# A change to a kernel

A Trainium2 kernel in raw Bass. Each change is traced through the code before it is run; then its result is given, and at the end why.

## The inputs

The reference program's inputs, by name, type and shape:

~~~text
L0_attn_hidden_states: float32 [4, 1024, 256]
L0_attn_ln_weight: float32 [256]
L0_attn_in_proj_w: float32 [1216, 256]
L0_attn_conv_w: float32 [640, 4]
L0_attn_conv_b: float32 [640]
L0_attn_dt_bias: float32 [64]
L0_attn_A_log: float32 [64]
L0_attn_D: float32 [64]
L0_attn_norm_weight: float32 [512]
L0_attn_out_proj_w: float32 [256, 512]
L0_ffn_gate_w: float32 [64, 256]
L0_ffn_experts_w1: float32 [64, 176, 256]
L0_ffn_experts_w2: float32 [64, 256, 176]
L0_ffn_shared_gate_up: float32 [704, 256]
L0_ffn_shared_down: float32 [256, 352]
~~~

## The kernel

This version passes the check below. Parts that the changes do not touch are left out, as marked.

~~~python
import numpy as np
import concourse.bass as bass
from concourse import mybir
from contextlib import ExitStack, contextmanager
F32 = mybir.dt.float32
ALU = mybir.AluOpType
ACT = mybir.ActivationFunctionType
B, T, H = 4, 1024, 256
CI, NS, NH, P = 512, 64, 64, 8
TAPS, CH = 4, 32
EPS = 1e-5
TILE = 128
NT = B * T // TILE
HALF = TILE // 2
# ... lines 15 to 18 left out
CT = TILE // CH
HQ = 4
HG = NH // HQ
GT = 4
NG = NT // GT
NE, EI, TOPK = 64, 176, 6
EK = EI // 2
SI = 2 * EI
SB = -(-SI // 128)
REGION = B * T
ROW = H + 3 * TOPK
PAGE = GT * TILE
PAGES = NE + B * T * TOPK // PAGE
FILL = PAGES * PAGE // (4 * NT)
# ... lines 33 to 36 left out
LEAD = 4
SLOTS = 8
def done(n, back=0):
    return n + 1 + LEAD - back
def wait_alone(eng, sem, value, passed):
    eng.wait_ge(sem, value)
    eng.sem_inc(passed, 1)
@contextmanager
def loop_semaphores(nc, names):
    with ExitStack() as ctx:
        sems = {name: ctx.enter_context(nc.semaphore(name)) for name in names.split()}
        with nc.Block() as block:
            @block.vector
            def _(dve):
                for s in sems.values():
                    dve.sem_inc(s, LEAD)
        yield sems
        with nc.Block() as block:
            @block.vector
# ... lines 56 to 64 stand in the diff
    NQ = NT // QT
    W = QT * NH
# ... lines 67 to 73 stand in the diff
        s = {name: once("p1_" + name) for name in names.split()}
        x_loaded = [once(f"p1_x_loaded{q}") for q in range(X)]
        xin = sb("p1_x", [128, X, GT, H])
        xl = sb("p1_xl", [128, 2, GT, H])
# ... lines 78 to 90 stand in the diff
        def group(a, g):
            return a[:, g * GT:(g + 1) * GT]
        @block.sync
        def _(sp):
            def load(g):
                if g >= X:
                    sp.wait_ge(s["normed"], g - X + 1)
                sp.dma_start(xin[:, g % X], group(x_tiles, g)).then_inc(x_loaded[g % X], 16)
            for g in range(X):
                load(g)
            for name in late:
                sp.dma_start(c[name][:], src[name]).then_inc(s["late_loaded"], 16)
            for g in range(X, NG):
# ... lines 104 to 111 stand in the diff
                q = g % 2
                dve.wait_ge(x_loaded[g % X], 16 * (g // X + 1))
                if g >= 2:
                    dve.wait_ge(s["normed"], g - 1)
                for t in range(GT):
                    last = nc.vector.bn_stats(st[:, q, t, :], xin[:, g % X, t, :])
# ... lines 118 to 126 left out
            def biases(g):
# ... lines 128 to 132 left out
                nc.vector.scalar_tensor_tensor(group(res["nbias"], g), mv[:, q, :, 0], -1.0, group(res["rstd"], g),
                                               ALU.mult, ALU.mult).then_inc(s["kept_stats"], 1)
            def add_bias(g):
                dve.wait_ge(s["dt_done"], g + 1)
                nc.vector.tensor_tensor(group(res["dt"], g), ps_dt[g % 2][:],
                                        c["dt_bias"][:, None, :].to_broadcast([128, GT, NH]),
# ... lines 139 to 142 left out
            def softplus(n):
# ... lines 144 to 153 left out
                nc.vector.scalar_tensor_tensor(res["dA"][:, n * QT:(n + 1) * QT, :], res["dt"][:, n * QT:(n + 1) * QT, :], -1.0,
                                               c["a_log"][:, None, :].to_broadcast([128, QT, NH]),
                                               ALU.mult, ALU.mult).then_inc(s["dA"], 1)
            def fold_dt(n):
                z = piece("dt", n)
                dve.wait_ge(s["exps0"], n + 1)
                nc.vector.scalar_tensor_tensor(piece("to_end", n), piece("to_end", n), 0.25, z, ALU.mult, ALU.mult)\
                    .then_inc(s["states_dt"], 1)
                dve.wait_ge(s["dA"], n + 1)
# ... lines 163 to 170 left out
                        last = nc.vector.tensor_scalar(c["w_dt"][:, k, :], c["w_dt"][:, k, :], c["ln_w"][:, k:k + 1], None,
                                                       ALU.mult)
# ... lines 173 to 191 left out
        def _(pool):
# ... lines 193 to 207 left out
            for g in range(NG):
                powers(g)
                if g == 2:
                    pool.wait_ge(s["late_loaded"], 16 * len(late))
# ... lines 212 to 215 left out
                if g >= 4:
                    b = g - 4
                    nc.gpsimd.tensor_scalar(c["w_out"][:, b, :], c["w_out"][:, b, :], c["norm_w"][:, b:b + 1], None, ALU.mult)
                    last = nc.gpsimd.tensor_scalar(kept["skip_diag"][:, b, :], c["ident"][:], c["skip"][:, b:b + 1], 0.5,
# ... lines 220 to 222 left out
        def _(act):
            def norm(g):
# ... lines 225 to 228 left out
                for t in range(GT):
                    last = nc.scalar.activation(xl[:, q, t, :], xin[:, g % X, t, :], ACT.Identity,
                                                bias=small[:, q, 3, t:t + 1], scale=small[:, q, 2, t:t + 1])
                last.then_inc(s["normed"], 1)
            def keep_xT(g):
                for k in range(KH):
                    act.wait_ge(s["turned"], KH * g + k + 1)
                    nc.scalar.activation(group(res["tokT"], g)[:, :, k, :],
                                         ps_turn[(KH * g + k) % 3][:].rearrange("p (a b) -> p a b", a=GT), ACT.Copy)                        .then_inc(s["kept_xT"], 1)
# ... lines 238 to 241 left out
                nc.scalar.activation(e[:, n], e[:, n], ACT.Exp, scale=-1.0).then_inc(s["small_exp"], 1)
            def log(n):
                act.wait_ge(s["one_more"], n + 1)
                nc.scalar.activation(lg[:, n], u[:, n], ACT.Ln).then_inc(s["log"], 1)
            def decay_exps(n):
# ... lines 247 to 257 stand in the diff
                if g < NG:
                    norm(g)
                if g == 0:
                    act.wait_ge(s["early_loaded"], 16 * len(early))
                    nc.scalar.activation(c["a_log"][:], c["a_log"][:], ACT.Exp).then_inc(s["a_exp"], 1)
                if 1 <= g < NG + 1:
# ... lines 264 to 275 left out
        def _(pe):
            def turn(g):
# ... lines 278 to 281 left out
                for k in range(KH):
# ... lines 283 to 285 left out
                    for t in range(GT):
                        last = nc.tensor.transpose(ps_turn[i % 3][:, t * TILE:(t + 1) * TILE],
                                                   xl[:, q, t, k * 128:(k + 1) * 128], c["ident"][:])
                    last.then_inc(s["turned"], 1)
            def dt(g):
# ... lines 291 to 294 left out
                for t in range(GT):
                    for k in range(KH):
                        last = nc.tensor.matmul(ps_dt[g % 2][:, t, :], res["tokT"][:, g * GT + t, k, :], c["w_dt"][:, k, :],
                                                start=(k == 0), stop=(k == KH - 1))
                last.then_inc(s["dt_done"], 1)
            def decay_sums(n):
                pe.wait_ge(s["dA"], n + 1)
                for k, name in enumerate(("later", "whole0", "whole1")):
                    i = 3 * n + k
# ... lines 304 to 317 stand in the diff
                if 1 <= g < NG + 1:
                    dt(g - 1)
                if g in (7, 8):
                    decay_sums(g - 7)
# ... lines 322 to 333 stand in the diff
            return ctx.enter_context(nc.sbuf_tensor(name, shape, F32))
        def bank(name):
            return ctx.enter_context(nc.psum_tensor(name, [128, 512], F32))
        xw = kept["xw"]
        acc = sb("acc", [128, NB, 2, HALF])
        th = sb("th", [128, NB, TILE])
        cv = sb("cv", [128, 2, NB, 2, HALF])
        gate = sb("gate", [128, 2, CI])
        gth = gate
        cx = kept["cx"]
# ... lines 344 to 355 stand in the diff
        ysq = et
        skip_diag = kept["skip_diag"]
        xin = sb("xin", [128, 2, H])
        xl = sb("xl", [128, 2, H])
        small = sb("small", [128, 2, 4])
        pa, pb, pc, pd, pg, ph = (bank(f"bank_{k}") for k in ("xbc", "bc", "out", "x", "diag", "off"))
        ring = [bank("ring0"), bank("ring1")]
        parts = (range(0, 2), range(2, NB))
        projected = [pa[:, 0:128], pa[:, 128:256], pb[:, 128:256], pb[:, 256:384], pb[:, 0:128]]
        cb = pb[:, 0:TILE].rearrange("p (b j l) -> p b j l", b=2, j=2)
        off = ph[:].rearrange("p (k b j l) -> p k b j l", k=XB, b=2, j=2)
# ... lines 367 to 380 stand in the diff
            def tokens(n):
                return [res["tokT"][:, bass.ds(n, 1), k, :].rearrange("p a b -> p (a b)") for k in range(KH)]
            def project_xbc(n, part):
                xt = tokens(n)
                pe.wait_ge(s[("gate", "cb_masked")[part]], done(n, 1))
                for b in parts[part]:
                    for k in range(KH):
                        last = nc.tensor.matmul(projected[b], c["w_xbc"][:, k, b * 128:(b + 1) * 128], xt[k],
                                                start=(k == 0), stop=(k == KH - 1))
                last.then_inc(s[("proj_x0", "proj_xbc")[part]], 1)
            def project_gate(n):
                xt = tokens(n)
                pe.wait_ge(s["tap0"], done(n))
                for b in range(XB):
                    for k in range(KH):
                        last = nc.tensor.matmul(pa[:, b * 128:(b + 1) * 128], c["w_gate"][:, k, b * 128:(b + 1) * 128],
                                                xt[k], start=(k == 0), stop=(k == KH - 1))
                last.then_inc(s["proj_gate"], 1)
            def turn(n, q):
                xbc = cv[:, q].rearrange("p a b c -> p a (b c)")
                pe.wait_ge(s["xbc"], done(n))
                nc.tensor.transpose(pb[:, 0:128], xbc[:, XB, :], c["ident"][:]).then_inc(s["turned_bc"], 1)
                pe.wait_ge(s["e_exp"], done(n, 1))
                for b in range(XB):
                    last = nc.tensor.transpose(pd[:, b * 128:(b + 1) * 128], xbc[:, b, :], c["ident"][:])
                last.then_inc(s["turned_x"], 1)
            def c_times_b(n, q):
                pe.wait_ge(s["moved_bc"], done(n))
                pe.wait_ge(s["b_kept"], done(n))
                for j in range(2):
# ... lines 411 to 431 stand in the diff
                pe.wait_ge(s["spread"], done(n))
                pe.wait_ge(s["y_both"], done(n, 1))
                if 0 in chunks:
                    for b in range(XB):
                        nc.tensor.matmul(pg[:, 128 * b:128 * b + 128], skip_diag[:, b, :], xbc[:, b, :],
                                         start=(b == 0), stop=False)
                for ch in chunks:
                    pe.wait_ge(s[f"m{ch}"], done(n))
                    for g in range(HG):
                        last = nc.tensor.matmul(pg[32 * (g % 4):32 * (g % 4) + 32,
                                                   128 * (g // 4) + CH * ch:128 * (g // 4) + CH * ch + CH],
                                                xbd[:, q, ch, g, :], m[:, q, ch, g, :], start=False,
                                                stop=(ch == CT - 1 and g >= HG - 4))
                if CT - 1 in chunks:
                    last.then_inc(s["y_diag"], 1)
            def states(n, q, j):
# ... lines 448 to 456 left out
                for b in range(2):
                    ch, rows = 2 * b + j, slice(CH * (2 * b + j), CH * (2 * b + j) + CH)
                    last = nc.tensor.matmul(ring[j][NS * b:NS * b + NS, :], bn[rows, q, :], xdec[rows, q, :],
                                            start=True, stop=True)
                last.then_inc(s[f"s{j}"], 1)
            def project_out(n, q):
                pe.wait_ge(s["y_gated"], done(n))
                pe.wait_ge(s["attn"], done(n, 1))
                for b in range(XB):
                    last = nc.tensor.matmul(pc[:, 0:H], y[:, q, b * 128:(b + 1) * 128], c["w_out"][:, b, :],
                                            start=(b == 0), stop=(b == XB - 1))
                pe.wait_ge(s["y_sq"], done(n))
                for b in range(XB):
# ... lines 470 to 483 stand in the diff
                within_chunks(n, q, (2, 3))
                if ahead > 0:
                    turn(n + 1, 1 - q)
                states(n, q, 0)
                if ahead > 0:
                    c_times_b(n + 1, 1 - q)
                if ahead > 1:
                    project_xbc(n + 2, 0)
                states(n, q, 1)
            project_xbc(0, 0)
            project_xbc(0, 1)
            project_gate(0)
# ... lines 496 to 507 stand in the diff
            def newest_tap(n, q):
                act.wait_ge(s["taps_halo"], done(n, 2))
                act.wait_ge(s["xbc"], done(n, 1))
                for blocks, ready, sem in zip(parts, ("proj_x0", "proj_xbc"), ("tap0", "tap1")):
                    act.wait_ge(s[ready], done(n))
                    for b in blocks:
                        src = projected[b].rearrange("p (a t) -> p a t", a=2)
                        nc.scalar.activation(xw[:, q, b, :, TAPS - 1:], src, ACT.Copy)
                        last = nc.scalar.activation(acc[:, b], src, ACT.Identity,
                                                    bias=c["conv_b"][:, b:b + 1], scale=c["conv_w"][:, b, TAPS - 1:TAPS])
# ... lines 518 to 526 left out
            def keep_b(n, q):
                act.wait_ge(s["turned_bc"], done(n))
                act.wait_ge(s["s1"], done(n, 2))
                nc.scalar.activation(bn[:, q], pb[:, 0:NS], ACT.Copy).then_inc(s["b_kept"], 1)
            def chunk_exps(n, chunks):
                for ch in chunks:
                    act.wait_ge(s[f"d{ch}"], done(n))
                    nc.scalar.activation(ring[ch % 2][:], ring[ch % 2][:], ACT.Exp).then_inc(s[f"e{ch}"], 1)
            def spread(n, q):
                act.wait_ge(s["x_dt"], done(n))
                act.wait_ge(s["y_diag"], done(n, 2))
                for ch in range(CT):
                    for h in range(HQ):
                        src = xdt[CH * ch:CH * ch + CH, q, :].rearrange("p (g h c) -> p g h c", h=HQ, c=P)[:, :, h, :]
                        last = nc.scalar.activation(xbd[CH * h:CH * h + CH, q, ch, :, P * h:P * h + P], src, ACT.Copy)
                last.then_inc(s["spread"], 1)
            def token_exps(n, q):
                act.wait_ge(s["e_sum"], done(n))
                act.wait_ge(s["out_done"], done(n, 2))
                nc.scalar.activation(et[:, q], pd[:], ACT.Exp).then_inc(s["e_exp"], 1)
            def layer_input(n, q, it):
                act.wait_ge(s[f"x_loaded{q}"], 16 * it + 16 + LEAD)
                act.wait_ge(s["attn"], done(n, 2))
                nc.scalar.activation(xl[:, q], xin[:, q], ACT.Identity, bias=res["nbias"][:, bass.ds(n, 1)],
                                     scale=res["rstd"][:, bass.ds(n, 1)]).then_inc(s["xl"], 1)
# ... lines 552 to 554 left out
            def tile_round(n, q, it, ahead=2):
                token_exps(n, q)
                chunk_exps(n, (2, 3))
                if ahead > 0:
                    conv_tanh(n + 1)
                    gate_tanh(n + 1, 1 - q)
                    keep_b(n + 1, 1 - q)
                    spread(n + 1, 1 - q)
                layer_input(n, q, it)
                if ahead > 1:
                    newest_tap(n + 2, q)
                if ahead > 0:
                    chunk_exps(n + 1, (0, 1))
                squares(n, q)
# ... lines 569 to 572 left out
            spread(0, 0)
            newest_tap(1, 1)
            chunk_exps(0, (0, 1))
            tile_round(0, 0, 0)
            with act.Fori(0, NT // 2 - 2) as it:
                tile_round(2 * it + 1, 1, it)
                tile_round(2 * it + 2, 0, it + 1)
            for n in range(NT - 3, NT):
# ... lines 581 to 610 stand in the diff
                sems = (("tap0", "tap0_older0", "tap0_older1", "conv0"), ("tap1", "tap1_older0", "tap1_older1", "conv"))[part]
                for k in range(TAPS - 1):
                    dve.wait_ge(s[sems[k]], done(n))
                    for b in parts[part]:
                        last = nc.vector.scalar_tensor_tensor(acc[:, b], xw[:, q, b, :, k:k + HALF],
                                                              c["conv_w"][:, b, k:k + 1], acc[:, b],
# ... lines 617 to 621 left out
                nc.vector.tensor_copy(xw[:, q, :, :, 0:TAPS - 1], xw[:, q, :, :, HALF:HALF + TAPS - 1])\
# ... lines 623 to 627 left out
            def silu_conv(n, q):
                dve.wait_ge(s["conv_tanh"], done(n))
                dve.wait_ge(s["y_diag"], done(n, 2))
# ... lines 631 to 634 left out
            def move_bc(n, q):
# ... lines 636 to 638 left out
                for b in range(2):
                    ct = xbc[NS:2 * NS, XB, HALF * b:HALF * b + HALF].rearrange("p (a b) -> p a b", a=2)
                    nc.vector.tensor_copy(cx[NS * b:NS * b + NS, q, :, b, :], ct)
                    bt = xbc[0:NS, XB, HALF * b:HALF * b + HALF].rearrange("p (a b) -> p a b", a=2)
                    last = nc.vector.tensor_copy(brep[NS * b:NS * b + NS, q],
                                                 bt[:, :, None, :].to_broadcast([NS, 2, HQ, CH]))
                last.then_inc(s["moved_bc"], 1)
            def scale_x(n, q):
                dve.wait_ge(s["turned_x"], done(n))
                dve.wait_ge(s["spread"], done(n, 2))
                px = pd[:].rearrange("p (h c) -> p h c", c=P)
                for out, by, sem in ((xdt, "dt", "x_dt"), (xdec, "to_end", "x_dec")):
                    if sem == "x_dec":
                        dve.wait_ge(s["s1"], done(n, 2))
                    f = res[by][:, bass.ds(n, 1), :].rearrange("p a b -> p (a b)")
                    nc.vector.tensor_tensor(out[:, q].rearrange("p (h c) -> p h c", c=P), px,
                                            f[:, :, None].to_broadcast([128, NH, P]), ALU.mult).then_inc(s[sem], 1)
            def mask_cb(n, q):
                dve.wait_ge(s["cb_done"], done(n))
                nc.vector.tensor_tensor(cbm[:, q], pb[:, 0:TILE].rearrange("p (a b) -> p a b", a=CT),
                                        c["until32q"][:, None, :].to_broadcast([128, CT, CH]), ALU.mult)\
                    .then_inc(s["cb_masked"], 1)
            def weigh(n, q, chunks):
                dve.wait_ge(s["cb_masked"], done(n))
# ... lines 663 to 670 stand in the diff
                f = res[f"decay{j}"][:, bass.ds(n, 1), :].rearrange("p a b -> p (a b)")
                dve.wait_ge(s[f"y_off{j}"], done(n))
                dve.wait_ge(s["state0" if j else "state1"], done(n) if j else done(n, 2))
                nc.vector.tensor_tensor(st, st, f[:, :, None].to_broadcast([128, NH, P]), ALU.mult)\
                    .then_inc(s[f"decayed{j}"], 1)
            def add_state(n, q, j):
                dve.wait_ge(s[f"decayed{j}"], done(n))
                dve.wait_ge(s[f"s{j}"], done(n))
                nc.vector.tensor_tensor(state[:, q], state[:, q], ring[j][:], ALU.add).then_inc(s[f"state{j}"], 1)
# ... lines 680 to 685 left out
            def gated_y(n, q):
                dve.wait_ge(s["y_scaled"], done(n))
                dve.wait_ge(s["y_diag"], done(n))
# ... lines 689 to 693 left out
            def mean_square(n, q):
                dve.wait_ge(s["out_done"], done(n))
                nc.vector.tensor_scalar(small[:, q, 0:1], pc[:, H:H + 1], 1.0 / CI, EPS, ALU.mult, ALU.add)\
                    .then_inc(s["ms_eps"], 1)
            def add_input(n, q):
                dve.wait_ge(s["rms"], done(n))
                dve.wait_ge(s["xl"], done(n))
# ... lines 701 to 703 left out
            def tile_round(n, q, ahead=True, behind=True):
                if ahead:
                    older_taps(n + 1, 1 - q, 0)
                weigh(n, q, (0, 1))
                if ahead:
                    older_taps(n + 1, 1 - q, 1)
                if behind:
                    mean_square(n - 1, 1 - q)
                weigh(n, q, (2, 3))
                if ahead:
                    silu_conv(n + 1, 1 - q)
                    move_bc(n + 1, 1 - q)
                if behind:
                    add_input(n - 1, 1 - q)
                if ahead:
                    scale_x(n + 1, 1 - q)
                    silu_gate(n + 1, 1 - q)
                decay_state(n, q, 0)
                add_state(n, q, 0)
                if ahead:
                    mask_cb(n + 1, 1 - q)
                decay_state(n, q, 1)
                scale_off(n, q)
                add_state(n, q, 1)
                gated_y(n, q)
# ... lines 729 to 742 left out
def route(nc, once, c, tok, x_tiles, x_rows):
# ... lines 744 to 749 left out
    with ExitStack() as ctx:
        def sb(name, shape, dt=F32):
            return ctx.enter_context(nc.sbuf_tensor(name, shape, dt))
        s = {name: once("p3_" + name) for name in names.split()}
        x_loaded = [once(f"p3_x_loaded{q}") for q in range(2)]
        xin = sb("p3_x", [128, 2, GT, H])
# ... lines 756 to 774 left out
        slot, row, scattered = tok["scatter_to"], tok["row"], tok["scattered"]
# ... lines 776 to 786 left out
        def _(sp):
            for n in range(NG):
                if n >= 2:
                    sp.wait_ge(s["x2"], n - 1)
                sp.dma_start(xin[:, n % 2], group(x_tiles, n)).then_inc(x_loaded[n % 2], 16)
        @block.vector
        def _(dve):
# ... lines 794 to 808 left out
            def add_attention(n):
                dve.wait_ge(s["a_norm"], n + 1)
                dve.wait_ge(x_loaded[n % 2], 16 * (n // 2 + 1))
                nc.vector.tensor_tensor(group(tok["x2"], n), an[:], xin[:, n % 2], ALU.add).then_inc(s["x2"], 1)
# ... lines 813 to 817 left out
            def hidden(n, b):
                rows, r, i = blocks[b][1], (n * SB + b) % 2, n * SB + b
# ... lines 820 to 1010 left out
        def _(act):
# ... lines 1012 to 1049 left out
            def gate_tanh(n, b):
                rows = blocks[b][1]
# ... lines 1052 to 1079 left out
        def _(pe):
# ... lines 1081 to 1098 left out
            def gate_up(n, b):
                i, rows = n * SB + b, blocks[b][1]
# ... lines 1101 to 1119 left out
                nc.tensor.matmul(cnt[:, 0:GT * NE], c["before"][:], sel[:, n % 2].rearrange("p a b -> p (a b)"),
                                 start=True, stop=False)
# ... lines 1122 to 1137 left out
def scatter_rows(nc, tok, n, tiles):
    r = n % 4
    for t in tiles:
        for k in range(TOPK):
            nc.gpsimd.indirect_dma_start(tok["x_rows"], bass.IndirectOffsetOnAxis(ap=tok["scatter_to"][:, r, t, k:k + 1], axis=0),
                                         tok["row"][:, r, t, :], None).then_inc(tok["scattered"][n], 16)
def tables(nc, once, c, tok, tab_ints, tab_floats):
    I32 = mybir.dt.int32
    J = MAXT // 128
    names = ("step counted ints_ready floats_ready ints_stored floats_stored ints_loaded floats_loaded")
    with ExitStack() as ctx:
        def sb(name, shape, dt=F32):
            return ctx.enter_context(nc.sbuf_tensor(name, shape, dt))
# ... lines 1151 to 1153 left out
        end = sb("p4_end", [128, NE])
        begin = sb("p4_begin", [128, NE])
# ... lines 1156 to 1159 left out
        ahead = sb("p4_ahead", [128, J, NE])
# ... lines 1161 to 1238 left out
        def _(sp):
            sp.wait_ge(s["floats_ready"], 1)
            sp.dma_start(tab_floats.rearrange("(p j) -> p j", p=128), floats[:]).then_inc(s["floats_stored"], 16)
            sp.wait_ge(s["floats_stored"], 16)
            sp.dma_start(tok["expert"][:, 0:MAXT], tab_floats[None, :].to_broadcast([128, MAXT])).then_inc(s["floats_loaded"], 16)
            sp.wait_ge(s["floats_loaded"], 16)
# ... lines 1245 to 1252 left out
def experts(nc, once, c, tok, dram, x_rows, y_rows):
# ... lines 1254 to 1259 left out
    with loop_semaphores(nc, names) as s, ExitStack() as ctx:
        def sb(name, shape, dt=F32):
            return ctx.enter_context(nc.sbuf_tensor(name, shape, dt))
        def banks(name):
            return [ctx.enter_context(nc.psum_tensor(f"p5_{name}{q}", [128, 512], F32)) for q in range(2)]
# ... lines 1265 to 1286 left out
        def _(sp):
            def load(e):
                freed = sp.value_load(tok["freed"][0:1, bass.ds(e, 1)], min_val=0, max_val=MAXT)
                sp.wait_ge(s["h"], freed + LEAD)
                sp.wait_ge(s["w_loaded"], 32 * e + LEAD)
                sp.dma_start(w1[:, bass.ds(e % WB, 1), :].rearrange("p a b -> p (a b)"),
                             dram["w1"][bass.ds(e, 1)].rearrange("a p b -> (a p) b")).then_inc(s["w_loaded"], 16)
                sp.wait_ge(s["y"], freed + LEAD)
                sp.dma_start(w2[:, bass.ds(e % WB, 1), :].rearrange("p a b -> p (a b)"),
                             dram["w2"][bass.ds(e, 1)].rearrange("a p b -> (a p) b")).then_inc(s["w_loaded"], 16)
# ... lines 1297 to 1300 left out
            sp.wait_ge(s["w_loaded"], 32 * NE + LEAD)
        @block.gpsimd
        def _(pool):
            def scatter(n, q):
                wait_alone(pool, s["targets"], done(n), s["pool_passed"])
                wait_alone(pool, s["y_kept"], done(n), s["pool_passed"])
# ... lines 1307 to 1316 left out
            for q in range(WIDE):
                wait_alone(pool, y_scattered[q], 16 * n_rounds + 16, s["pool_passed"])
        @block.tensor
        def _(pe):
            def turn(n, q, it):
                pe.wait_ge(s[f"x_loaded{q}"], 16 * it + 16 + LEAD)
# ... lines 1323 to 1326 left out
            def up(n, q):
                e, buffer_2 = expert_of(pe, n)
                buffer = e % WB
                pe.wait_ge(s["w_loaded"], 32 * e + 32 + LEAD)
# ... lines 1331 to 1365 left out
        def _(dve):
# ... lines 1367 to 1369 left out
            def keep_xT(n, q):
                dve.wait_ge(s["turned"], done(n))
                dve.wait_ge(s["h"], done(n, 2))
                nc.vector.tensor_copy(xT[:, q % 2], ps_x[q % 2][:, 0:KH * TILE]).then_inc(s["xT"], 1)
# ... lines 1374 to 1410 left out
        def _(act):
            def load_x(n, q):
                page = act.value_load(tok["page"][0:1, bass.ds(n, 1)], min_val=0, max_val=PAGES * PAGE // 128 - 1)
                act.dma_start(xe[:, q], pages[bass.ds(page, 1)].rearrange("a p r -> (a p) r")).then_inc(s[f"x_loaded{q}"], 16)
# ... lines 1415 to 1418 left out
            def keep_hT(n, q):
                act.wait_ge(s["h_turned"], done(n))
                act.wait_ge(s["y"], done(n, 2))
                nc.scalar.activation(hT[:, q % 2], ps_t[q % 2][0:EK, 0:2 * TILE], ACT.Copy).then_inc(s["hT"], 1)
# ... lines 1423 to 1431 left out
            with act.Fori(0, rounds(act)) as it:
                for q in range(WIDE):
# ... lines 1434 to 1440 left out
                    act.wait_ge(y_scattered[q], 16 * it + 16)
                    nc.scalar.activation(ys[:, q], ps_y[q % 2][:, 0:H], ACT.Identity, scale=weight[:, q]).then_inc(s["y_kept"], 1)
            n_rounds = rounds(act)
            for q in range(WIDE):
                wait_alone(act, s[f"x_loaded{q}"], 16 * n_rounds + 16 + (16 if q < 2 else 0) + LEAD, s["act_passed"])
def combine(nc, c, tok, y_rows, out):
# ... lines 1447 to 1449 left out
    with ExitStack() as ctx:
        def sb(name, shape, dt=F32):
            return ctx.enter_context(nc.sbuf_tensor(name, shape, dt))
        s = {name: ctx.enter_context(nc.semaphore("p6_" + name)) for name in names.split()}
        loaded = [ctx.enter_context(nc.semaphore(f"p6_loaded{q}")) for q in range(WIDE)]
        stored = [ctx.enter_context(nc.semaphore(f"p6_stored{q}")) for q in range(2)]
        yg = sb("p6_y", [128, WIDE, TOPK, H])
        acc = sb("p6_acc", [128, 2, GT, H])
        res = sb("p6_res", [128, 2, GT, H])
# ... lines 1459 to 1464 left out
        def _(sp):
            for n in range(NT):
                if n >= WIDE:
                    sp.wait_ge(s["summed"], n - WIDE + 1)
                sp.dma_start(yg[:, n % WIDE], y_of[n][:, 0:TOPK, :]).then_inc(loaded[n % WIDE], 16)
# ... lines 1470 to 1476 left out
                nc.tensor.matmul(total[g % 4][:, t], c["ident"][:], tok["shared"][:, n, :], start=True, stop=False)
                for k in range(TOPK):
                    last = nc.tensor.matmul(total[g % 4][:, t], c["ident"][:], yg[:, n % WIDE, k, :], start=False,
                                            stop=(k == TOPK - 1))
# ... lines 1481 to 1488 left out
        def _(dve):
# ... lines 1490 to 1504 left out
            def result(g):
# ... lines 1506 to 1508 left out
                nc.vector.tensor_tensor(res[:, g % 2], acc[:, g % 2], tok["x2"][:, GT * g:GT * g + GT, :], ALU.add)\
                    .then_inc(s["result"], 1)
            for g in range(NG):
# ... lines 1512 to 1515 left out
            nbias(NG - 1)
            result(NG - 1)
        @block.scalar
        def _(act):
            for g in range(NG):
# ... lines 1521 to 1526 left out
                last.then_inc(s["norm"], 1)
                act.wait_ge(s["result"], g + 1)
                act.dma_start(out[:, GT * g:GT * g + GT, :], res[:, g % 2]).then_inc(stored[g % 2], 16)
            for q in range(2):
                act.wait_ge(stored[q], 16 * (NG // 2))
# ... lines 1532 to 1537 stand in the diff
        def sb(name, shape, dt=F32):
            return ctx.enter_context(nc.sbuf_tensor(name, shape, dt))
        def once(name):
            return ctx.enter_context(nc.semaphore(name))
        c = {name: sb("c_" + name, list(ap.shape)) for name, ap in src.items()}
        tokT = sb("tokT", [128, NT, KH, TILE])
        attn = tokT[:].rearrange("p n k t -> p n (k t)")
        zero = sb("zero", [128, H])
# ... lines 1546 to 1559 stand in the diff
               "xm": attn, "x2": sb("x2", [128, NT, H]), "shared": sb("shared", [128, NT, H]),
               "run": sb("run", [128, NE]), "tile": sb("tile", [1, MAXT + 8], mybir.dt.int32),
               "page": sb("page", [1, MAXT + 8], mybir.dt.int32), "expert": sb("expert", [128, MAXT + 8]),
               "page_key": sb("page_key", [128, NG + 1, NE]), "page_id": sb("page_id", [128, NG + 1, NE]),
               "freed": sb("freed", [1, NE], mybir.dt.int32), "rounds": sb("rounds", [1, 1], mybir.dt.int32)}
        with ExitStack() as inner:
            tok["row"] = inner.enter_context(nc.sbuf_tensor("row", [128, 4, GT, ROW], F32))
            route(nc, once, c, tok, dram["x"], x_rows)
            tables(nc, once, c, tok, tab_ints, tab_floats)
        experts(nc, once, c, tok, dram, x_rows, y_rows)
        combine(nc, c, tok, y_rows, out)
def constants():
    p, l = np.arange(128)[:, None], np.arange(128)[None, :]
    same = (p // CH) == (l // CH)
    f = np.float32
# ... lines 1575 to 1581 stand in the diff
    k["before"] = p < l
    k["all"] = np.ones((128, 128))
    k["expert"] = np.broadcast_to(np.arange(NE), (128, NE))
    k["region"] = np.broadcast_to(np.arange(NE) * PAGE, (128, NE))
    k["key"] = np.broadcast_to(np.arange(NE) * (REGION // PAGE) + 1, (128, NE))
    token = np.arange(B * T).reshape(NT, 128).T
    k["token"] = (token[:, :, None] * SLOTS + np.arange(TOPK) + 1).reshape(128, NT, TOPK)
    k["blank"] = (B * T + p) * SLOTS + np.arange(4) + 1
    k["tile"] = np.arange(MAXT).reshape(128, -1)
    return {n: np.ascontiguousarray(a, dtype=f) for n, a in k.items()}
def kernel(L0_attn_hidden_states, L0_attn_ln_weight, L0_attn_in_proj_w, L0_attn_conv_w, L0_attn_conv_b, L0_attn_dt_bias,
# ... lines 1593 to 1596 left out
    def columns(a):
        return np.asarray(a).reshape(-1, 128).T
    def rows(a):
        a = np.asarray(a)
        return a.reshape(-1, 128, a.shape[1]).transpose(1, 0, 2)
    def everywhere(a):
        return np.broadcast_to(np.asarray(a), (128, len(a)))
    x = np.asarray(L0_attn_hidden_states)
    tiles = x.reshape(PAIRS, 2, NT // PAIRS, HALF, H).transpose(1, 3, 2, 0, 4).reshape(128, NT, H)
    w_in = np.asarray(L0_attn_in_proj_w)
    arrays = constants()
    arrays["w_gate"] = rows(w_in[:CI].T)
    arrays["w_xbc"] = rows(w_in[CI:CI + NB * 128].T)
# ... lines 1610 to 1631 left out
    src = {n: nc.dram_tensor("in_" + n, a.shape, F32, kind="ExternalInput").ap() for n, a in arrays.items()}
    dram = {n: nc.dram_tensor("in_" + n, a.shape, F32, kind="ExternalInput").ap() for n, a in big.items()}
# ... lines 1634 to 1638 left out
~~~

## The check

Each version is built for the chip and then run in the instruction-level simulator with its race detector on. The run must end, and the outputs must be finite and agree with the reference within bounds. A version can fail by a data race, a semaphore race, a deadlock, NaN or inf, wrong values, a read of memory that it has not written, or a refusal by the build. The simulator fills memory that was never written with NaN and refuses most reads of bytes that still belong to an earlier tile. The race detector takes semaphore waits and drains, with what follows from them, as order. Queue order serves between TensorE's matmuls and transposes, except in the row-tile case below; on another engine it does not order a compute instruction's write after an earlier compute instruction's read, whatever the distance. It also counts as data races, when nothing orders them, two engines on one PSUM bank and 32-partition quadrant, reads included; two matmuls from different row tiles of one tiling mode into one bank and quadrant; and two Pool instructions in which different Q7 cores both read or both write the same 16 partitions, the cores being counted from each operand's start partition. A wait on an engine's compute instruction covers its earlier compute instructions. Most reads of SBUF or PSUM bytes last written under another tensor's name are refused, padding included.

## Change 1, to the kernel above

~~~diff
--- before.py
+++ after.py
@@ -56,9 +56,9 @@
             def _(dve):
                 for s in sems.values():
                     dve.sem_clear(s)
-def prepare(nc, once, c, src, res, kept, x_tiles):
+def prepare(nc, once, c, src, res, kept, x_tiles, cum_rows):
     early = ("ident", "minus_half", "ln_w", "w_dt", "dt_bias", "a_log", "later", "whole0", "whole1")
-    late = ("w_xbc", "w_gate", "conv_b", "conv_w", "until32", "until32q", "until", "ones", "w_out", "norm_w", "skip")
+    late = ("w_xbc", "w_gate", "conv_b", "conv_w", "until32q", "until", "spread", "ones", "w_out", "norm_w", "skip")
     later = [name for name in src if name not in early + late]
     X = 3
     QT = 8
@@ -67,7 +67,7 @@
     names = ("early_loaded late_loaded later_loaded w_dt_scaled a_exp weights_scaled "
              "stats mean_var var scale eps_var rstd nbias kept_stats normed turned kept_xT dt_done dt_kept "
              "absolute small_exp one_more log correction correction2 softplus dA sums0 sums1 sums2 exps0 exps1 exps2 states_dt halved "
-             "permuted permuted_kept")
+             "summed_rows sums_kept sums_stored0 sums_stored1")
     with ExitStack() as ctx:
         def sb(name, shape):
             return ctx.enter_context(nc.sbuf_tensor(name, shape, F32))
@@ -78,13 +78,14 @@
         st = sb("p1_st", [128, 2, GT, 6])
         mv = sb("p1_mv", [128, 2, GT, 2])
         small = sb("p1_small", [128, 2, 4, GT])
+        cum = sb("p1_cum", [NH, 2, GT * TILE])
         e = sb("p2_e", [128, NQ, W])
         u = sb("p2_u", [128, NQ, W])
         lg = sb("p2_l", [128, NQ, W])
         ps_turn = [ctx.enter_context(nc.psum_tensor(f"p1_turn{q}", [128, GT * TILE], F32)) for q in range(3)]
         ps_dt = [ctx.enter_context(nc.psum_tensor(f"p1_dt{q}", [128, GT, NH], F32)) for q in range(2)]
         ps = [ctx.enter_context(nc.psum_tensor(f"p2_sum{k}", [128, W], F32)) for k in range(2)]
-        ps_perm = ctx.enter_context(nc.psum_tensor("p2_perm", [128, CT, QT * HG], F32))
+        ps_rows = ctx.enter_context(nc.psum_tensor("p2_rows", [NH, GT, TILE], F32))
         block = ctx.enter_context(nc.Block())
         def piece(name, n):
             return res[name][:, n * QT:(n + 1) * QT, :].rearrange("p a b -> p (a b)")
@@ -104,8 +105,14 @@
                 load(g)
             for name in later:
                 sp.dma_start(c[name][:], src[name]).then_inc(s["later_loaded"], 16)
+            for g in range(NG):
+                sp.wait_ge(s["sums_kept"], g + 1)
+                sp.dma_start(cum_rows[:, g * GT * TILE:(g + 1) * GT * TILE],
+                             cum[:, g % 2]).then_inc(s[f"sums_stored{g % 2}"], 16)
             sp.wait_ge(s["late_loaded"], 16 * len(late))
             sp.wait_ge(s["later_loaded"], 16 * len(later))
+            for q in range(2):
+                sp.wait_ge(s[f"sums_stored{q}"], 16 * (NG // 2))
         @block.vector
         def _(dve):
             def moments(g):
@@ -247,11 +254,11 @@
                 for k, name in enumerate(("to_end", "decay0", "decay1")):
                     act.wait_ge(s[f"sums{k}"], n + 1)
                     nc.scalar.activation(piece(name, n), ps[(3 * n + k) % 2][:], ACT.Exp).then_inc(s[f"exps{k}"], 1)
-                act.wait_ge(s["permuted"], n + 1)
-                for ch in range(CT):
-                    last = nc.scalar.activation(res["dAp"][:, ch, n * QT:(n + 1) * QT, :],
-                                                ps_perm[:, ch].rearrange("p (a b) -> p a b", a=QT), ACT.Copy)
-                last.then_inc(s["permuted_kept"], 1)
+                for g in (2 * n, 2 * n + 1):
+                    act.wait_ge(s["summed_rows"], g + 1)
+                    if g >= 2:
+                        act.wait_ge(s[f"sums_stored{g % 2}"], 16 * (g // 2))
+                    nc.scalar.activation(cum[:, g % 2], ps_rows[:].rearrange("h a b -> h (a b)"), ACT.Copy).then_inc(s["sums_kept"], 1)
             for name in early:
                 act.dma_start(c[name][:], src[name]).then_inc(s["early_loaded"], 16)
             for g in range(NG + 5):
@@ -304,14 +311,13 @@
                     if i >= 2:
                         pe.wait_ge(s[f"exps{(i - 2) % 3}"], (i - 2) // 3 + 1)
                     nc.tensor.matmul(ps[i % 2][:], c[name][:], piece("dA", n), start=True, stop=True).then_inc(s[f"sums{k}"], 1)
-                if n:
-                    pe.wait_ge(s["permuted_kept"], n)
-                for ch in range(CT):
-                    for h in range(HQ):
-                        dA = res["dA"][:, n * QT:(n + 1) * QT, :].rearrange("p a (g h) -> p a g h", h=HQ)[:, :, :, h]
-                        last = nc.tensor.matmul(ps_perm[CH * h:CH * h + CH, ch, :], c["ident"][:, CH * ch:CH * ch + CH], dA,
-                                                start=True, stop=True)
-                last.then_inc(s["permuted"], 1)
+                pe.wait_ge(s["late_loaded"], 16 * len(late))
+                for g in (2 * n, 2 * n + 1):
+                    if g:
+                        pe.wait_ge(s["sums_kept"], g)
+                    for t in range(GT):
+                        last = nc.tensor.matmul(ps_rows[:, t], res["dA"][:, g * GT + t, :], c["until"][:], start=True, stop=True)
+                    last.then_inc(s["summed_rows"], 1)
             for g in range(NG + 4):
                 if g < NG:
                     turn(g)
@@ -322,12 +328,15 @@
                 if g == 11:
                     decay_sums(2)
                     decay_sums(3)
-def scan(nc, c, res, kept, x_tiles, x_rows):
+def scan(nc, c, res, kept, x_tiles, x_rows, cum_rows):
     names = ("proj_x0 proj_xbc proj_gate tap0 tap0_older0 tap0_older1 conv0 tap1 tap1_older0 tap1_older1 conv taps_halo conv_tanh xbc gate_tanh gate turned_x turned_bc moved_bc b_kept "
-             "cb_done cb_masked masked_dA stage_dA "
+             "cb_done cb_masked cum_loaded0 cum_loaded1 "
              "d0 d1 d2 d3 e0 e1 e2 e3 m0 m1 m2 m3 x_dt x_dec spread y_diag e_sum e_exp y_off0 y_off1 "
              "s0 s1 decayed0 state0 decayed1 state1 "
              "y_scaled y_both y_gated y_sq out_done ms_eps rms xl attn x_loaded0 x_loaded1 filled pool_passed")
+    cum_t = cum_rows.rearrange("h (n t) -> n h t", t=TILE)
+    cum_l = cum_rows.rearrange("(g h) (n c l) -> n c h g l", h=HQ, c=CT, l=CH)
+    cum_s = cum_rows.rearrange("(g h) (n c l) -> n c g h l", h=HQ, c=CT, l=CH)
     blank_rows = x_rows.rearrange("(a p b) r -> a p (b r)", p=112, b=FILL // 112)
     with loop_semaphores(nc, names) as s, ExitStack() as ctx:
         def sb(name, shape):
@@ -344,12 +353,12 @@
         brep = sb("brep", [128, 2, 2, HQ, CH])
         bn = sb("bn", [128, 2, NS])
         cbm = sb("cbm", [128, 2, CT, CH])
-        v = sb("v", [128, 2, CT, HG, CH])
-        m = v
-        dst = sb("dst", [128, 2, CI])
+        m = sb("m", [128, 2, CT, HG, CH])
         xdt = sb("xdt", [128, 2, CI])
         xdec = sb("xdec", [128, 2, CI])
         xbd = kept["xbd"]
+        by_end, by_begin = kept["by_end"], kept["by_begin"]
+        cum = sb("cum", [NH, 2, TILE])
         et = sb("et", [128, 2, CI])
         state = kept["state"]
         y = sb("y", [128, 2, CI])
@@ -367,14 +376,30 @@
         block = ctx.enter_context(nc.Block())
         @block.sync
         def _(sp):
-            with sp.Fori(0, NT // 2) as it:
+            def load_sums(n, q):
+                sp.dma_start(cum[:, q], cum_t[bass.ds(n, 1)].rearrange("a h t -> (a h) t")).then_inc(s[f"cum_loaded{q}"], 16)
+                for ch in range(CT):
+                    sp.dma_start(by_end[CH * ch:CH * ch + HQ, q, :].rearrange("h (g l) -> h g l", g=HG),
+                                 cum_l[bass.ds(n, 1), ch].rearrange("a h g l -> (a h) g l")).then_inc(s[f"cum_loaded{q}"], 16)
+                    sp.dma_start(by_begin[CH * ch + HQ:CH * ch + HQ + HG, q, :].rearrange("g (h l) -> g h l", h=HQ),
+                                 cum_s[bass.ds(n, 1), ch].rearrange("a g h l -> (a g) h l")).then_inc(s[f"cum_loaded{q}"], 16)
+            def tile_round(n, q, ahead=True):
+                sp.wait_ge(s["xl"], done(n, 2))
+                sp.dma_start(xin[:, q], x_tiles[:, bass.ds(n, 1), :].rearrange("p a b -> p (a b)")).then_inc(s[f"x_loaded{q}"], 16)
+                for j in range(4):
+                    sp.dma_start(blank_rows[bass.ds(4 * n + j, 1)].rearrange("a p r -> (a p) r"),
+                                 kept["fill"][0:112].rearrange("p a b -> p (a b)")).then_inc(s["filled"], 16)
+                if ahead:
+                    sp.wait_ge(s["d3"], done(n))
+                    sp.wait_ge(s["e_sum"], done(n))
+                    load_sums(n + 2, q)
+            load_sums(0, 0)
+            load_sums(1, 1)
+            with sp.Fori(0, NT // 2 - 1) as it:
                 for q in range(2):
-                    n = 2 * it + q
-                    sp.wait_ge(s["xl"], done(n, 2))
-                    sp.dma_start(xin[:, q], x_tiles[:, bass.ds(n, 1), :].rearrange("p a b -> p (a b)")).then_inc(s[f"x_loaded{q}"], 16)
-                    for j in range(4):
-                        sp.dma_start(blank_rows[bass.ds(4 * n + j, 1)].rearrange("a p r -> (a p) r"),
-                                     kept["fill"][0:112].rearrange("p a b -> p (a b)")).then_inc(s["filled"], 16)
+                    tile_round(2 * it + q, q)
+            tile_round(NT - 2, 0, ahead=False)
+            tile_round(NT - 1, 1, ahead=False)
             sp.wait_ge(s["filled"], 16 * 4 * NT + LEAD)
         @block.tensor
         def _(pe):
@@ -411,21 +436,22 @@
                     last = nc.tensor.matmul(cb[:, :, j, :], brep[:, q, j].rearrange("p a b -> p (a b)"),
                                             cx[:, q, j].rearrange("p a b -> p (a b)"), start=True, stop=True)
                 last.then_inc(s["cb_done"], 1)
-            def decay_sums(n, q, chunks):
-                pe.wait_ge(s["masked_dA"], done(n))
+            def decay_sums(n, q, chunks, use):
+                pe.wait_ge(s[f"cum_loaded{q}"], 16 * (2 * CT + 1) * use + 16 * (2 * CT + 1) + LEAD)
                 for ch in chunks:
                     if ch >= 2:
                         pe.wait_ge(s[f"m{ch - 2}"], done(n))
                     else:
                         pe.wait_ge(s[f"state{ch}"], done(n, 1))
-                    nc.tensor.matmul(ring[ch % 2][:], c["later"][:], v[:, q, ch].rearrange("p a b -> p (a b)"),
+                for ch in chunks:
+                    rows = slice(CH * ch, CH * ch + HQ + HG)
+                    nc.tensor.matmul(ring[ch % 2][:], by_begin[rows, q, :], by_end[rows, q, :],
                                      start=True, stop=True).then_inc(s[f"d{ch}"], 1)
             def token_sums(n, q):
-                pe.wait_ge(s["stage_dA"], done(n))
                 pe.wait_ge(s["x_dec"], done(n))
                 for b in range(XB):
-                    last = nc.tensor.matmul(pd[:, b * 128:(b + 1) * 128], dst[:, q, b * 128:(b + 1) * 128],
-                                            c["until"][:], start=True, stop=True)
+                    last = nc.tensor.matmul(pd[:, b * 128:(b + 1) * 128], c["spread"][0:NH, b * 128:(b + 1) * 128],
+                                            cum[:, q], start=True, stop=True)
                 last.then_inc(s["e_sum"], 1)
             def within_chunks(n, q, chunks):
                 xbc = cv[:, q].rearrange("p a b c -> p a (b c)")
@@ -470,14 +496,14 @@
                     last = nc.tensor.matmul(pc[:, H:H + 1], ysq[:, q, b * 128:(b + 1) * 128], c["ones"][:, 0:1],
                                             start=(b == 0), stop=(b == XB - 1))
                 last.then_inc(s["out_done"], 1)
-            def tile_round(n, q, ahead=2, behind=True):
+            def tile_round(n, q, use, ahead=2, behind=True):
                 if ahead > 0:
                     project_xbc(n + 1, 1)
-                decay_sums(n, q, (0, 1))
+                decay_sums(n, q, (0, 1), use)
                 if behind:
                     project_out(n - 1, 1 - q)
                 token_sums(n, q)
-                decay_sums(n, q, (2, 3))
+                decay_sums(n, q, (2, 3), use)
                 within_chunks(n, q, (0, 1))
                 if ahead > 0:
                     project_gate(n + 1)
@@ -496,12 +522,12 @@
             turn(0, 0)
             c_times_b(0, 0)
             project_xbc(1, 0)
-            tile_round(0, 0, behind=False)
+            tile_round(0, 0, 0, behind=False)
             with pe.Fori(0, NT // 2 - 2) as it:
-                tile_round(2 * it + 1, 1)
-                tile_round(2 * it + 2, 0)
+                tile_round(2 * it + 1, 1, it)
+                tile_round(2 * it + 2, 0, it + 1)
             for n in range(NT - 3, NT):
-                tile_round(n, n % 2, ahead=min(2, NT - 1 - n))
+                tile_round(n, n % 2, n // 2, ahead=min(2, NT - 1 - n))
             project_out(NT - 1, 1)
         @block.scalar
         def _(act):
@@ -581,30 +607,13 @@
                 tile_round(n, n % 2, n // 2, ahead=min(2, NT - 1 - n))
         @block.gpsimd
         def _(pool):
-            def stage(n, q):
-                wait_alone(pool, s["e_sum"], done(n, 2), s["pool_passed"])
-                dA = res["dA"][:, bass.ds(n, 1), :].rearrange("p a b -> p (a b)")
-                nc.gpsimd.tensor_copy(dst[:, q].rearrange("p (a b) -> p a b", b=P),
-                                      dA[:, :, None].to_broadcast([128, NH, P])).then_inc(s["stage_dA"], 1)
-                pool.wait_ge(s["y_diag"], done(n, 2))
-                for ch in range(CT):
-                    dA = res["dAp"][:, ch, bass.ds(n, 1), :].rearrange("p a b -> p (a b)")
-                    last = nc.gpsimd.tensor_tensor(v[:, q, ch], dA[:, :, None].to_broadcast([128, HG, CH]),
-                                                   c["until32"][:, None, :].to_broadcast([128, HG, CH]), ALU.mult)
-                last.then_inc(s["masked_dA"], 1)
             def rms(n, q):
                 pool.wait_ge(s["ms_eps"], done(n))
                 nc.gpsimd.tensor_tensor(small[:, q, 1:2], small[:, q, 0:1], c["minus_half"][:, 0:1], ALU.pow)\
                     .then_inc(s["rms"], 1)
-            stage(0, 0)
-            stage(1, 1)
-            with pool.Fori(0, NT // 2 - 1) as it:
+            with pool.Fori(0, NT // 2) as it:
                 for q in range(2):
-                    n = 2 * it + q
-                    rms(n, q)
-                    stage(n + 2, q)
-            rms(NT - 2, 0)
-            rms(NT - 1, 1)
+                    rms(2 * it + q, q)
         @block.vector
         def _(dve):
             def older_taps(n, q, part):
@@ -663,8 +672,8 @@
                 dve.wait_ge(s["y_diag"], done(n, 2))
                 for ch in chunks:
                     dve.wait_ge(s[f"e{ch}"], done(n))
-                    nc.vector.tensor_tensor(m[:, q, ch], ring[ch % 2][:].rearrange("p (a b) -> p a b", a=HG),
-                                            cbm[:, q, ch][:, None, :].to_broadcast([128, HG, CH]), ALU.mult)\
+                    nc.vector.scalar_tensor_tensor(m[:, q, ch], ring[ch % 2][:].rearrange("p (a b) -> p a b", a=HG), 1.0,
+                                                   cbm[:, q, ch][:, None, :].to_broadcast([128, HG, CH]), ALU.min, ALU.mult)\
                         .then_inc(s[f"m{ch}"], 1)
             def decay_state(n, q, j):
                 st = state[:, q].rearrange("p (h c) -> p h c", c=P)
@@ -1532,6 +1541,7 @@
 def build(nc, src, dram, out):
     x_rows = nc.dram_tensor("x_rows", (PAGES * PAGE, ROW), F32, kind="Internal").ap()
     y_rows = nc.dram_tensor("y_rows", ((B * T + 128) * SLOTS, H), F32, kind="Internal").ap()
+    cum_rows = nc.dram_tensor("cum_rows", (NH, NT * TILE), F32, kind="Internal").ap()
     tab_ints = nc.dram_tensor("tile_ints", (2, MAXT), mybir.dt.int32, kind="Internal").ap()
     tab_floats = nc.dram_tensor("tile_floats", (MAXT,), F32, kind="Internal").ap()
     with ExitStack() as ctx:
@@ -1546,14 +1556,14 @@
         with ExitStack() as inner:
             res, kept = {"tokT": tokT, "attn": attn}, {"zero": zero}
             for name, shape in (("rstd", [128, NT]), ("nbias", [128, NT]), ("dt", [128, NT, NH]), ("dA", [128, NT, NH]),
-                                ("to_end", [128, NT, NH]), ("decay0", [128, NT, NH]), ("decay1", [128, NT, NH]),
-                                ("dAp", [128, CT, NT, HG])):
+                                ("to_end", [128, NT, NH]), ("decay0", [128, NT, NH]), ("decay1", [128, NT, NH])):
                 res[name] = inner.enter_context(nc.sbuf_tensor("r_" + name, shape, F32))
             for name, shape in (("fill", [128, FILL // 112, ROW]), ("xw", [128, 2, NB, 2, TAPS - 1 + HALF]), ("cx", [128, 2, 2, 2, CH]),
                                 ("xbd", [128, 2, CT, HG, HQ * P]), ("state", [128, 2, CI]), ("skip_diag", [128, XB, 128])):
                 kept[name] = inner.enter_context(nc.sbuf_tensor(name, shape, F32))
-            prepare(nc, once, c, src, res, kept, dram["x"])
-            scan(nc, c, res, kept, dram["x"], x_rows)
+            kept["by_end"], kept["by_begin"] = c["by_end"], c["by_begin"]
+            prepare(nc, once, c, src, res, kept, dram["x"], cum_rows)
+            scan(nc, c, res, kept, dram["x"], x_rows, cum_rows)
         tok = {"x_rows": x_rows, "scatter_to": sb("scatter_to", [128, 4, GT, TOPK], mybir.dt.uint32),
                "scattered": [once(f"scattered{n}") for n in range(NG)],
                "zero": zero,
@@ -1575,7 +1585,11 @@
     k = {"ident": np.eye(128), "ones": np.ones((128, 4)), "minus_half": np.full((128, 8), -0.5)}
     k["later"] = same & (p > l)
     k["until"] = same & (p <= l)
-    k["until32"] = (p % CH) <= l[:, :CH]
+    row = np.arange(128) % CH
+    by_head, by_group = (row[:, None] == np.arange(HQ)), (row[:, None] - HQ == np.arange(HG))
+    k["by_begin"] = np.broadcast_to(np.repeat(by_head, CH, axis=1)[:, None, :], (128, 2, HQ * CH))
+    k["by_end"] = np.broadcast_to(-1.0 * np.repeat(by_group, CH, axis=1)[:, None, :], (128, 2, HG * CH))
+    k["spread"] = (np.arange(CI)[None, :] // P) == p
     k["until32q"] = 0.25 * ((p % CH) <= l[:, :CH])
     for j in range(2):
         k[f"whole{j}"] = (p // CH) == 2 * (l // NS) + j
~~~

### Trace

1. Hunks in order.
- `prepare` gains `cum_rows`. `late` swaps `until32` for `spread`, so it stays at 11 names.
- Semaphores `permuted*` become `summed_rows sums_kept sums_stored0/1`.
- `p1_cum` [64,2,512] is new, and `ps_perm` becomes `ps_rows` (one bank).
- SP stores 8 groups. ACT copies `ps_rows` to `cum`. PE forms running sums with `c["until"]`.
- In `scan`, `masked_dA stage_dA` become `cum_loaded0/1`. `v` and `dst` go, `m` is its own tensor, and `cum` [64,2,128] is new.
- SP gets `load_sums`. PE `decay_sums` uses K=20 rows, and `token_sums` uses K=64.
- Pool loses `stage`. DVE `weigh` takes min with 1.
- `build` adds DRAM `cum_rows` and drops `dAp`. Constants `by_begin`, `by_end` and `spread` are new.

2. Algebra of the running sums. `matmul(ps_rows[:, t], res["dA"][:, g * GT + t, :], c["until"][:])` has stationary [128,64] and moving [128,128], giving cum[head, token] over p<=l inside the 32-token chunk. Group g covers tiles 4g..4g+3. For n=3, g is 6 and 7, tiles 24..31, which is exactly the dA piece 3 awaited by `s["dA"], n+1`. The output is 4·128 fp32 = 2 KiB, one bank. Banks are 3+2+2+1 = 8, as before.

3. Do `ps_rows` accesses collide? PE waits `sums_kept >= g` before group g, and ACT waits `summed_rows >= g+1` before reading. g=0 has no earlier reader. g=1 waits for 1, g=7 for 7. PE and ACT alternate strictly.

4. `p1_cum` reuse: ACT at g=2 waits `sums_stored0 >= 16`, at g=7 `sums_stored1 >= 48`. SP issues store g after `sums_kept >= g+1`, so at most one store per parity is open. SP ends on 64 for each, with NG//2 = 4. All 8·512 = 4096 columns of `cum_rows` are written and landed before the block closes, so scan's DRAM reads have a completed producer.

5. Can prepare deadlock? At n=0, PE's third decay matmul already waits exps0, so PE already depends on ACT being in `decay_exps(0)`. The new wait for sums_kept 1 needs only exps0..2 and the first copy, whose producers are earlier in PE's queue. ACT's first store wait (g=2) needs SP past its loads; `load(7)` waits normed 5. PE reaches n=1 at its g=8, after turns through 7, and those need normed 8. SP is therefore free. `until` is in `late`, and PE waits all 16·11 before reading it.

6. Operand layout in scan. HG=16, so each chunk has rows 32ch..32ch+19. Rows 0..3: `by_begin` is [h==h'] and `by_end` is cum[(g h), l]. Rows 4..19: `by_begin` is cum[(g h), s] and `by_end` is -[g==g']. The product at partition (h,s), column (g,l) is cum[l]-cum[s]. The constants use `row == h` and `row - HQ == g` with `np.repeat(...,CH)`, matching columns 32h+s and 32g+l. The DMAs overwrite only 0..3 of `by_end` and 4..19 of `by_begin`.

7. Who writes all 20 rows first? The constants are in `later`, loaded under `c_by_end`/`c_by_begin` and awaited by SP at prepare's end. `kept` aliases the same tensors, so the names agree. The rest come from `load_sums`. The DMA destinations take partitions from dim 0, with in-row (g l) or (h l) after it, so no later dimension steps partitions.

8. Counts: one `load_sums` is 1+8 = 9 DMAs, 144. PE waits 144·use+144+4. Tiles 0 and 1 wait 148; tile 2 (it=0, use 1) 292; tiles 30 and 31 (use 15) 2308. SP loads 0 and 1, then n+2 for n=0..29, which is 16 loads per parity. Can the next load's increments satisfy the current wait? SP first waits `d3 >= done(n)`, which PE raises after both `cum_loaded` waits of tile n. No.

9. Overwriting live buffers: `by_*[q]` are read by d0..d3, and `cum[q]` by `token_sums`, which sits before d2/d3. SP waits on d3 and e_sum before the refill, covering every reader. `token_sums` lacks a cum wait, but `decay_sums(n, q, (0, 1), use)` earlier on PE took it.

10. Row tiles. d0..d3 now run from rows 0, 32, 64, 96. The Trainium skill's tensor engine page allows K=32 row tiles at those starts. d0/d2 share ring0 and d1/d3 share ring1. Queue order does not serve across row tiles of one tiling mode in one bank and quadrant, so d0/d2 and d1/d3 need a wait or an explicit drain between them. d2 waits m0(n), which follows e0 and hence d0; d3 likewise waits m1. d0/d1 wait state0/state1 of n-1, whose adds waited s0/s1, covering the `states` matmuls. d0 and d1 target different banks. The waits inside `states` are in left-out lines, untouched here.

11. Do the hoisted waits deadlock? d0(n) now also waits state1(n-1). DVE reaches that after mask_cb(n), scale_off(n-1) and earlier work; `c_times_b(n)` and `states(n-1,1)` precede on PE. ACT's `token_exps(n-1)` precedes its `chunk_exps(n,(0,1))`, so nothing visible before state1(n-1) needs e0(n). d2 waiting m1 needs d1 only, already issued.

12. SP's new waits against x loads: x(n) is issued after d3(n-1). d3(n-1) needs ACT's first exps of n-1 in ACT round n-2, hence x(n-2) only, issued earlier. No cycle.

13. Removed Pool waits: e_sum(n-2) guarded `dst` and y_diag(n-2) guarded `v`. `m` is now DVE-written, and `weigh` keeps `y_diag, done(n, 2)`. Pool `rms` writes `small[:,q,1]`; DVE's reader `add_input(n-2)` precedes `mean_square(n)` in DVE order, and waiting on ms_eps covers earlier DVE work. DVE's rewrite of column 0 follows its rms(n-2) wait.

14. `token_sums`: spread[0:64] against cum gives cum[c//8, t], the old result. x_dec(n) still protects `pd` from DVE's reads. Both operands start at partition 0 with K=64.

15. For l<s the exponent is now positive and Exp may reach inf in `ring`. `scalar_tensor_tensor(..., 1.0, ..., ALU.min, ALU.mult)` turns inf into 1 before the mask's 0 multiplies it, so no NaN forms. For l>=s the value is at most 1, so min is neutral. One PSUM and one SBUF input is legal on VectorE. fp32 cancellation error is small within 32 tokens. Inf transiently in PSUM depends on unseen inputs.

16. Space in bytes per partition. Constants grow 4096+1024+2048-128 = 7040. Prepare: +7040+4096-8192 = +2944, against visible buffers near 158 KB plus constants of tens of KB, below 208 KiB. Scan: 7040-8192-4096+1024 = -4224. Route, experts and combine grow by 7040, and their totals lie in left-out lines, so they cannot be formed.

17. Weighing: no printed line leaves an access unordered. The remaining risks are the 7040 bytes in later phases and an inf before min. The riskiest new access is SP's refill of `by_end`/`by_begin`/`cum`, closed by `sp.wait_ge(s["d3"], done(n))` with the e_sum wait. The forecast is that the version passes.

Verdict before the run: it passes the check (chance of passing: 77 in 100).

### Result

The version produced NaN or inf.

~~~text
NonfiniteError: dt.float32@ring0_set:[[512, 128], [1, 512]]_acted has 21570 nonfinite elements, 32.9132080078125%
~~~

## Trying a fix

Steps 15 and 17 name this fault: the inf in `ring`. The message's `ring0`, its [128, 512] pattern and `acted` fit `chunk_exps`; 21570 of 65536 results is 32.9%. The check refuses them at the Exp, so `ALU.min` in `weigh` is too late; the exponent must be capped first.

~~~diff
--- before.py
+++ after.py
@@ -331,5 +331,5 @@
 def scan(nc, c, res, kept, x_tiles, x_rows, cum_rows):
     names = ("proj_x0 proj_xbc proj_gate tap0 tap0_older0 tap0_older1 conv0 tap1 tap1_older0 tap1_older1 conv taps_halo conv_tanh xbc gate_tanh gate turned_x turned_bc moved_bc b_kept "
-             "cb_done cb_masked cum_loaded0 cum_loaded1 "
+             "cb_done cb_masked cum_loaded0 cum_loaded1 capped "
              "d0 d1 d2 d3 e0 e1 e2 e3 m0 m1 m2 m3 x_dt x_dec spread y_diag e_sum e_exp y_off0 y_off1 "
              "s0 s1 decayed0 state0 decayed1 state1 "
@@ -558,5 +558,7 @@
                 for ch in chunks:
                     act.wait_ge(s[f"d{ch}"], done(n))
-                    nc.scalar.activation(ring[ch % 2][:], ring[ch % 2][:], ACT.Exp).then_inc(s[f"e{ch}"], 1)
+                    nc.scalar.activation(ring[ch % 2][:], ring[ch % 2][:], ACT.Relu, scale=-1.0).then_inc(s["capped"], 1)
+                    act.wait_ge(s["capped"], done(4 * n + ch))
+                    nc.scalar.activation(ring[ch % 2][:], ring[ch % 2][:], ACT.Exp, scale=-1.0).then_inc(s[f"e{ch}"], 1)
             def spread(n, q):
                 act.wait_ge(s["x_dt"], done(n))
~~~

Relu of -x followed by Exp with scale -1 gives exp(min(x, 0)), so finite sums yield at most about 1 and kept entries are unchanged. ACT waits only on its own increment, in the order 4n+ch, so no cross-engine cycle appears. One more semaphore is needed. The remaining risks are the semaphore total, the 7040 extra bytes in later phases, and a race or rounding error that the first stop hid. Chance of passing: 77 in 100.

The patched version passed the check.

The run bears out that capping the exponent before Exp ends the stop, and that the later phases' space and the added semaphore fit; the patched version was not run on a chip. The patch cures the overflow, since Relu with scale -1 leaves Exp nothing positive. It gives up no part of the change but adds a second ScalarE pass over `ring` for each chunk, with a wait between. `ALU.min` in `weigh` now has next to nothing to cap and could go; no run tested that.

## Why change 1 failed

The check lists NaN or inf as a failure of its own, and the message shows that this covers a value on the way: it names a tensor after an activation, not an output. So each exponential must itself stay finite, whatever a later instruction does to its result.

`res["dA"]` is formed with the factor -1.0 from `dt` and an exponentiated `a_log`. With `dt` positive, as `softplus` implies (its lines are partly left out), it is negative and the running sum falls with the token. For l < s, cum[l] - cum[s] is therefore positive. Those pairs are 496 of 1024, or 48.4%, so overflow in a large part of them fits the share reported. Before the change, `v` was masked by `until32` ahead of the matmul, so those entries were exp(0) = 1.

On a chip (not run) the failing version is likely unharmed: the inf lands in PSUM, `min` makes it 1 and the mask makes it 0. The Trainium skill's ScalarE page gives exp of +Inf as +Inf; that VectorE's min turns it into 1 is inferred.

The trace in hindsight. Step 15 stood at the fault and closed it on the wrong test: it rested on `min` preventing NaN and left the inf to "unseen inputs". The check lists NaN or inf as a failure beside the demand for finite outputs, and `chunk_exps` writes its value before `weigh` sees it. The diff itself pointed to overflow: a clamp at 1.0 is useful mainly because unmasked values above 1 exist, and a plain product would make inf times 0 a NaN. Up to 31 decay terms add up for l < s, with no bound printed. Step 17 listed the inf as a remaining risk yet named the SP refill as the riskiest access. Its other risk, the 7040 bytes in the later phases, did not come about: the patched version keeps them and passes. The counts of 144 per load and 2308 at the end recount correctly.

To carry over. When a change moves a causal mask from before an exponential to after it, work out the sign and size of the masked exponents and ask whether the exponential's own output stays finite, not only whether a later clamp hides it.
